# A change to a kernel

A Trainium2 kernel in raw Bass. Each change is traced through the code before it is run; then its result is given, and at the end why.

## The inputs

From the reference program:

~~~python
kernel_name = 'mk_lm_tower_d1_tok_ids256_r4_1c4cf9'
~~~

The reference program's inputs, by name, type and shape:

~~~text
x: int32 [8, 256]
L0_tok_byte_embed: float32 [64, 32]
L0_tok_channel_embed: float32 [4, 32]
L0_tok_start_token: float32 [32]
L0_tok_in_w: float32 [64, 32]
L0_tok_in_b: float32 [64]
L0_tok_conv_w: float32 [6, 64, 64, 3]
L0_tok_conv_b: float32 [6, 64]
L0_tok_pw_w: float32 [6, 64, 64]
L0_tok_pw_b: float32 [6, 64]
L0_tok_out1_w: float32 [64, 64]
L0_tok_out1_b: float32 [64]
L0_tok_out2_w: float32 [64, 64]
L0_tok_out2_b: float32 [64]
L0_attn_Q: float32 [8, 64, 64]
L0_attn_E: float32 [8, 64, 64]
L0_ffn_ln1_w: float32 [64]
L0_ffn_ln2_w: float32 [64]
L0_ffn_wq: float32 [64, 64]
L0_ffn_wk: float32 [32, 64]
L0_ffn_wv: float32 [32, 64]
L0_ffn_wo: float32 [64, 64]
L0_ffn_router_w: float32 [8, 64]
L0_ffn_w1: float32 [8, 170, 64]
L0_ffn_w2: float32 [8, 64, 170]
L0_ffn_w3: float32 [8, 170, 64]
~~~

## The kernel

This version passes the check below. Parts that the changes do not touch are left out, as marked.

~~~python
import concourse.bass as bass
from concourse import mybir
from contextlib import ExitStack
import numpy as np
B, T, C, V, EMB = 8, 256, 64, 64, 32
LAYERS, TAPS, PAD = 6, 3, 64
HEADS = 8
NH, NKV, HD = 4, 2, 16
NE, HID, MAIN = 8, 170, 128
REM = HID - MAIN
PAIRS, TILES, P = 4, 16, 128
CH = NE + NE // 2
NEG = -1e30
ATT_SCALE, FFN_SCALE = 64.0, 16.0
def tower(nc, x, tcn_w, tcn_b, out2_b, emb, in_b, attn_q, attn_e, qkv_w, wo_t, ln1, ln2, router,
          w1m, w1r, w3m, w3r, w2m, w2r, cos_t, sin_t, out):
    f32, f16, bf16, i32 = mybir.dt.float32, mybir.dt.float16, mybir.dt.bfloat16, mybir.dt.int32
    ALU = mybir.AluOpType
    ACT = mybir.ActivationFunctionType
    AX = mybir.AxisListType.X
    NBLK = 3 * LAYERS + LAYERS + 2
    ctx = ExitStack()
    with ctx:
        def sb(name, shape, dt=f32):
            return ctx.enter_context(nc.sbuf_tensor(name, shape, dt))
        def sem(name):
            return ctx.enter_context(nc.semaphore(name))
        bank = [ctx.enter_context(nc.psum_tensor(f"bank{i}", [P, 512], f32)) for i in range(8)]
        NW, NX = NBLK * P, 4 * (PAD + T)
# ... lines 30 to 34 left out
        qkT = early[0:96, 0:TILES * 6 * P // 2].bitcast(bf16).rearrange("p (g n t) -> p g n t", n=6, t=P)
# ... lines 36 to 48 left out
        identb = sb("identb", [P, P], bf16)
        trimul = sb("trimul", [P, 64])
        mask_t = sb("mask_t", [P, 4, P], bf16)
        mask_s = sb("mask_s", [P, 4, P], bf16)
        selh = sb("selh", [3 * NH, NH, P], bf16)
        neghalf = sb("neghalf", [P, 4])
        L = sb("L", [P, TILES, V])
# ... lines 56 to 63 left out
        qwh = sb("qwh", [P, 2, 4, P], f16)
        ew = sb("ew", [P, 4, C])
        sTs = sb("sTs", [P, TILES, P], f16)
        shared = sb("shared", [P, 2 * CH * 512])
        bdT = shared[:, 0:4096].rearrange("p (n u) -> p n u", u=P)
        bdS = shared[:, 4096:8192].rearrange("p (n u) -> p n u", u=P)
        bdM = shared[:, 8192:11264].rearrange("p (b k u) -> p b k u", k=3, u=P)
        om = shared[:, 11264:12288].rearrange("p (a c) -> p a c", a=2)
        hh = shared[:, :].rearrange("p (a j c) -> p a j c", a=2, j=CH)
        qT = sb("qT", [P, 2, 4, 512])
        oT = sb("oT", [P, 2, 4, P])
        xf = sb("xf", [P, TILES, C])
        hx = sb("hx", [P, TILES, C])
# ... lines 77 to 79 left out
        NWO = NH * C + NH
# ... lines 81 to 91 left out
        nmT = sb("nmT", [3 * NH, 2, 2, P], bf16)
# ... lines 93 to 105 left out
        w2s = sb("w2s", [P, NE, C])
        w2x = sb("w2x", [P, NE // 2, P])
        x2 = idx[:, :, :].rearrange("p a b -> p (a b)").bitcast(f32).rearrange("p (g c) -> p g c", c=C)
        fTs = onehot[:, :, :].rearrange("p a b -> p (a b)").bitcast(f16).rearrange("p (g c) -> p g c", c=P)
# ... lines 110 to 114 left out
        sil = qT[:, :, 3, :]
        moe = qst[:, :, :, :, :, :].rearrange("p a b c d e -> p (a b c d e)")[:, 0:2 * 2 * NE * C].bitcast(f32) \
            .rearrange("p (a e c) -> p a e c", a=2, e=NE)
        fin = L
        names = ["ld_tok", "ld_emb", "ld_tcn0", "ld_tcn1", "ld_attn", "ld_ffn", "ld_w1", "ld_w3", "ld_w2", "stored",
# ... lines 120 to 126 left out
                 "nms_ready", "nmT_ps", "nmT_ready", "p2_ps", "exp2_ready", "y_ps", "y_ready", "yT_ps", "yT_ready",
                 "wo_ps", "x2_ready", "ym_ready", "ss_ready", "r2_ready", "fs_ready", "fsplit_ready", "trf_ps", "fTs_ready",
                 "rt_ps", "rexp_in", "rexp_ready", "gate_ready", "a_ps", "b_ps", "sil_ready", "hh_ready", "w2_ps",
                 "mix_ready", "fin_ready", "wts_ready", "w1cast", "wt_zero_low", "wt_zero_high"]
        S = {n: sem(n) for n in names}
        QKV_BANK = (5, 5, 2, 0)
        STACK_B = {0: (6, 7), 1: (8, 9), 2: (10, 11), 4: (12, 13), 5: (14, 15)}
# ... lines 134 to 139 left out
        def _(sp):
# ... lines 141 to 177 left out
            for n, (wm, wr, s) in enumerate(((w1m, w1r, "ld_w1"), (w3m, w3r, "ld_w3"))):
                if n:
                    sp.wait_ge(S["w1cast"], 1)
                for half in range(2):
                    q = slice(64 * half, 64 * half + 64)
                    sp.dma_start(w1s[q, 0:NE, :], wm[:, :, :]).then_inc(S[s], 16)
                    sp.dma_start(w1s[q, NE:CH, :].rearrange("c k (two r) -> c (k two) r", two=2)[:, :, 0:REM],
                                 wr[:, :, :]).then_inc(S[s], 16)
            ov = out.rearrange("(hf p) (tt q) c -> q p hf tt c", hf=2, tt=2)
            for g in range(TILES):
                p_, hf, tt = g // 4, (g // 2) % 2, g % 2
                sp.wait_ge(S["fin_ready"], g + 1)
                sp.dma_start(ov[:, p_, hf, tt, :], fin[:, g, :]).then_inc(S["stored"], 16)
            sp.wait_ge(S["stored"], 16 * TILES)
        @block.gpsimd
        def _(pool):
            n = [0]
            def link(ins):
                n[0] += 1
                ins.then_inc(S["gchain"], 1)
                pool.wait_ge(S["gchain"], n[0])
            made = [0]
            def const(ins):
                made[0] += 1
                ins.then_inc(S["consts"], 1)
                pool.wait_ge(S["consts"], made[0])
            nc.gpsimd.iota(vcol_i[0:64, :], [[0, 1]], base=0, channel_multiplier=1).then_inc(S["bd_zero"], 1)
# ... lines 205 to 317 left out
            third_split(PAIRS - 1)
            for p in range(PAIRS):
                g4 = slice(4 * p, 4 * p + 4)
                link(nc.gpsimd.tensor_tensor(hx[:, g4, :], h[:, g4, :], x2[:, g4, :], ALU.add))
            for g in range(TILES):
                pool.wait_ge(S["mix_ready"], g + 1)
                m = moe[:, g % 2, :, :]
                link(nc.gpsimd.tensor_tensor(m[:, 0:4, :], m[:, 0:4, :], m[:, 4:8, :], ALU.add))
                link(nc.gpsimd.tensor_tensor(m[:, 0:2, :], m[:, 0:2, :], m[:, 2:4, :], ALU.add))
                link(nc.gpsimd.tensor_tensor(m[:, 0, :], m[:, 0, :], m[:, 1, :], ALU.add))
                nc.gpsimd.tensor_tensor(fin[:, g, :], m[:, 0, :], hx[:, g, :], ALU.add).then_inc(S["fin_ready"], 1)
        @block.scalar
        def _(act):
            def conv_gelu(l, gm):
                act.wait_ge(S["conv_ps"], 2 * l + gm + 1)
                if l:
                    act.wait_ge(S["pw_ps"], 2 * (l - 1) + gm + 1)
                nc.scalar.activation(hid1[:, gm, :], bank[gm][:, :], ACT.Gelu,
                                     bias=bt[:, l:l + 1]).then_inc(S["hid_ready"], 1)
# ... lines 337 to 400 left out
            def stacked(g):
                act.wait_ge(S["stk_ps"], g + 1)
                nc.scalar.copy(qkT[:, g, :, :].rearrange("p a b -> p (a b)"),
                               bank[stack_bank(g)][0:96, 0:384].bitcast(bf16)).then_inc(S["stk_ready"], 1)
# ... lines 405 to 435 left out
            def y_rows(b):
                act.wait_ge(S["y_ps"], b + 1)
                if b >= 2:
                    act.wait_ge(S["wo_ps"], 2 * b - 2)
                nc.scalar.copy(yT[:, b % 2, :], bank[7][:, 0:T]).then_inc(S["yT_ready"], 1)
            def f_rows(p, b_):
                act.wait_ge(S["trf_ps"], p + 1)
                nc.scalar.copy(fTs[:, 4 * p:4 * p + 4, :].rearrange("p a b -> p (a b)"),
                               bank[b_][:, 0:256].bitcast(f16)).then_inc(S["fTs_ready"], 1)
            def router_exp(p):
                act.wait_ge(S["rexp_in"], p + 1)
                nc.scalar.activation(lg[:, p % 2, :, :], lg[:, p % 2, :, :], ACT.Exp).then_inc(S["rexp_ready"], 1)
            h_rows(2)
            stacked(4)
            stacked(5)
            for b in range(B + 1):
                if b >= 1:
                    y_rows(b - 1)
                if b in (6, 7):
                    f_rows(b - 6, 1)
                if b in (7, 8):
                    router_exp(b - 7)
                for u in range(3):
                    if u == 1 and b in STACK_B:
                        stacked(STACK_B[b][0])
                    if b < B:
                        probs(b, u)
                if b in STACK_B:
                    stacked(STACK_B[b][1])
                if b == 1:
                    h_rows(3)
            for n in range(PAIRS):
                for j in range(CH):
                    u = CH * n + j
                    if n == 0 and j == 2:
                        f_rows(2, 6)
                    if n == 0 and j == 9:
                        f_rows(3, 6)
                    if n == 1 and j == 3:
                        router_exp(2)
                        router_exp(3)
                    act.wait_ge(S["a_ps"], u + 1)
                    if u >= 2:
                        act.wait_ge(S["hh_ready"], u - 1)
                    nc.scalar.activation(sil[:, u % 2, :], bank[u % 2][:, :], ACT.Silu,
                                         scale=1.0 / FFN_SCALE).then_inc(S["sil_ready"], 1)
        @block.vector
        def _(dve):
            n = [0]
            def link(ins):
                n[0] += 1
                ins.then_inc(S["vchain"], 1)
                dve.wait_ge(S["vchain"], n[0])
            V_ = nc.vector
            V_.memset(Wt[0:64, :, 64:P], 0.0).then_inc(S["wt_zero_high"], 1)
            link(V_.memset(embc[:, :, :], 1.0))
            link(V_.memset(startc[:, :], 1.0))
# ... lines 493 to 529 left out
                    V_.tensor_copy(stat[0:1, 11, 0:1], vcol[0:1, :]).then_inc(S["wts_ready"], 1)
# ... lines 531 to 637 left out
            def exact_parts(p):
                if p >= 2:
                    dve.wait_ge(S["stk_ps"], 4 * (p - 1))
                r6 = rope[:, :, :].rearrange("p a (n e) -> p a n e", e=HD)
                t6 = rot[:, :, :].rearrange("p a (n e) -> p a n e", e=HD)
                d_ = qst[:, p % 2, :, :, :, :]
                link(V_.tensor_copy(d_[:, :, :, 0, :], r6))
                link(V_.tensor_tensor(t6, r6, d_[:, :, :, 0, :], ALU.subtract))
                link(V_.tensor_copy(d_[:, :, 0:4, 3, :], t6[:, :, 0:4, :]))
                link(V_.tensor_copy(d_[:, :, 4:6, 1, :], t6[:, :, 4:6, :]))
                V_.tensor_tensor(d_[:, :, 0:4, 5, :], t6[:, :, 0:4, :], d_[:, :, 0:4, 3, :], ALU.subtract)
                V_.tensor_tensor(d_[:, :, 4:6, 2, :], t6[:, :, 4:6, :], d_[:, :, 4:6, 1, :], ALU.subtract)
                V_.tensor_copy(d_[:, :, 0:4, 1, :], d_[:, :, 0:4, 0, :])
                V_.tensor_copy(d_[:, :, 0:4, 2, :], d_[:, :, 0:4, 0, :])
                V_.tensor_copy(d_[:, :, 0:4, 4, :], d_[:, :, 0:4, 3, :])
                V_.tensor_copy(d_[:, :, 4:6, 3, :], d_[:, :, 4:6, 0, :])
                V_.tensor_copy(d_[:, :, 4:6, 5, :], d_[:, :, 4:6, 0, :])
                V_.tensor_copy(d_[:, :, 4:6, 4, :], d_[:, :, 4:6, 1, :]).then_inc(S["split_ready"], 1)
                dve.wait_ge(S["split_ready"], p + 1)
# ... lines 657 to 713 left out
            def share(g):
                b = g // 2
                dve.wait_ge(S["wo_ps"], g + 1)
                if b >= 2:
                    dve.wait_ge(S["x2_ready"], b - 1)
                link(V_.reciprocal(rec[:, g, :], bank[2][:, NH * C:NWO]))
                V_.tensor_tensor(ym[:, b % 2, g % 2, :, :], bank[2][:, 0:NH * C].rearrange("p (n c) -> p n c", n=NH),
                                 rec[:, g, :].unsqueeze(2).to_broadcast([P, NH, C]), ALU.mult) \
                    .then_inc(S["ym_ready"], 1)
            def rms_square(p):
                g4 = slice(4 * p, 4 * p + 4)
                dve.wait_ge(S["x2_ready"], 2 * p + 2)
                link(V_.tensor_tensor(sqr[:, p % 2, :, :], x2[:, g4, :], x2[:, g4, :], ALU.mult))
                link(V_.tensor_reduce(stat[:, 10, g4], sqr[:, p % 2, :, :], AX, ALU.add))
                V_.tensor_scalar(stat[:, 7, g4], stat[:, 10, g4], 1.0 / C, 1e-6, ALU.mult, ALU.add) \
                    .then_inc(S["ss_ready"], 1)
            def rms_rows(p):
                g4 = slice(4 * p, 4 * p + 4)
                dve.wait_ge(S["r2_ready"], p + 1)
                if p >= 2:
                    dve.wait_ge(S["fsplit_ready"], p - 1)
                V_.tensor_tensor(s2[:, p % 2, :, 0, :], x2[:, g4, :], bc4(stat[:, 8, g4]), ALU.mult) \
                    .then_inc(S["fs_ready"], 1)
            def b8(ap):
                return ap.unsqueeze(2).to_broadcast([P, 4, NE])
            def router_in(p):
                g4 = slice(4 * p, 4 * p + 4)
                dve.wait_ge(S["rt_ps"], p + 1)
                l_ = lg[:, p % 2, :, :]
                ps = bank[1 if p < 2 else 7][:, 0:4 * NE].rearrange("p (a e) -> p a e", a=4)
                link(V_.tensor_reduce(stat[:, 10, g4], ps, AX, ALU.max))
                link(V_.tensor_tensor(l_, ps, b8(stat[:, 10, g4]), ALU.subtract))
                V_.tensor_scalar(l_, l_, 1.0 / FFN_SCALE, None, ALU.mult).then_inc(S["rexp_in"], 1)
            def gates(p):
                g4 = slice(4 * p, 4 * p + 4)
                dve.wait_ge(S["rexp_ready"], p + 1)
# ... lines 750 to 770 left out
            for b in range(B + 1):
# ... lines 772 to 776 left out
                    ln2_d(3)
                if b == 3:
                    exact_parts(3)
                if b in (4, 6, 8):
                    rms_rows((b - 4) // 2)
                if b in (7, 8):
                    router_in(b - 7)
                if b + 1 < B:
                    max_out(b + 1)
                if b == 0:
                    ln2_c(3)
                    exact_parts(2)
                if b >= 1:
                    share(2 * b - 2)
                if b == 2:
                    rotary(3)
                if b in (3, 5, 7):
                    rms_square((b - 3) // 2)
                if b >= 1:
                    share(2 * b - 1)
                if b in (7, 8):
                    gates(b - 7)
            def mix(g):
                dve.wait_ge(S["w2_ps"], g + 1)
                if g >= 2:
                    dve.wait_ge(S["fin_ready"], g - 1)
                V_.tensor_tensor(moe[:, g % 2, :, :], bank[4 + g % 2][:, :].rearrange("p (e c) -> p e c", e=NE),
                                 gate[:, g, :].unsqueeze(2).to_broadcast([P, NE, C]), ALU.mult) \
                    .then_inc(S["mix_ready"], 1)
            for n_ in range(PAIRS + 1):
                for j in range(CH):
                    u = CH * n_ + j
                    if n_ < PAIRS:
                        dve.wait_ge(S["sil_ready"], u + 1)
                        dve.wait_ge(S["b_ps"], u + 1)
                        if n_ >= 2:
                            dve.wait_ge(S["w2_ps"], 4 * (n_ - 1))
                        V_.scalar_tensor_tensor(hh[:, n_ % 2, j, :], bank[2 + u % 2][:, :], 1.0 / FFN_SCALE,
                                                sil[:, u % 2, :], ALU.mult, ALU.mult).then_inc(S["hh_ready"], 1)
                    if n_ == 0 and j == 1:
                        rms_square(PAIRS - 1)
                    if n_ == 0 and j == 4:
                        rms_rows(PAIRS - 1)
                    if n_ == 0 and j == 7:
                        router_in(2)
                    if n_ == 1 and j == 1:
                        router_in(3)
                    if n_ == 1 and j in (4, 7):
                        gates(2 + (j - 4) // 3)
                    if n_ and j % 3 == 2:
                        mix(4 * (n_ - 1) + j // 3)
        @block.tensor
        def _(pe):
            def mm(out_, l_, r_, a, z, skip=False):
                return nc.tensor.matmul(out_, l_, r_, start=a, stop=z, skip_group_check=skip)
            pe.wait_ge(S["embc_ready"], 1)
# ... lines 833 to 836 left out
            for gm in range(2):
                pe.wait_ge(S["onehot_ready"], gm + 1)
                mm(bank[gm][:, :].rearrange("p (b t) -> p b t", b=2)[:, :, 1:T], table[:, :],
                   onehot[:, 2 * gm:2 * gm + 2, 1:T], True, True).then_inc(S["emb_ps"], 1)
            for l in range(LAYERS):
                d = 2 ** l
# ... lines 843 to 955 left out
            def rows(p):
                pe.wait_ge(S["hsplit_ready"], p + 1)
                before = (("logits_read", 2), ("v_ready", 1), ("q_ready", TILES), ("nmT_ready", 3))[p]
                pe.wait_ge(S[before[0]], before[1])
                b_ = bank[QKV_BANK[p]]
                for a in range(4):
                    r = nc.tensor.transpose(b_[:, 64 * a:64 * a + 64].bitcast(f16),
                                            shlB[:, a, :, :].rearrange("p a b -> p (a b)"), ident16[:, :])
                r.then_inc(S["trh_ps"], 1)
            def qkv(p):
                pe.wait_ge(S["hTs_ready"], p + 1)
                if p == 0:
                    pe.wait_ge(S["w1cast"], 1)
                if p == PAIRS - 1:
                    pe.wait_ge(S["nmT_ready"], 4)
                for a in range(4):
                    for w in range(2):
                        r = mm(bank[QKV_BANK[p]][:, P * a:P * a + P], hTs[:, 4 * p + a, :], qkvh[:, w, :], w == 0, w == 1)
                r.then_inc(S["qkv_ps"], 1)
            def stack(g):
                p = g // 4
                pe.wait_ge(S["split_ready"], p + 1)
                if g < 2:
                    pe.wait_ge(S[("bdT_ready", "M_ready")[g]], PAIRS)
                else:
                    pe.wait_ge(S["stk_ready"], g - 1 if g < 6 else g)
                for n_ in range(6):
                    r = nc.tensor.transpose(bank[stack_bank(g)][0:96, 64 * n_:64 * n_ + 64].bitcast(bf16),
                                            qst[:, p % 2, g % 4, n_, :, :].rearrange("p a b -> p (a b)"),
                                            identb[:, :])
                r.then_inc(S["stk_ps"], 1)
            def scores_for_max(b):
                pe.wait_ge(S["stk_ready"], 2 * b + 2)
                for u in range(3):
                    U = 3 * b + u
                    if U == 0:
                        pe.wait_ge(S["consts"], 14)
                        pe.wait_ge(S["q_ready"], TILES)
                    if U == 1:
                        pe.wait_ge(S["om_ready"], TILES)
                    if U >= 2:
                        pe.wait_ge(S["max_ready"], U - 1)
                    o = bank[3 + U % 2]
                    if u == 0:
                        mm(o[:, :], identb[:, :], mask_t[:, :, :].rearrange("p a b -> p (a b)"), True, False)
                        for n_ in range(NH):
                            r = mm(o[:, P * n_:P * n_ + P], qkT[:, 2 * b, n_, :], qkT[:, 2 * b, NH + n_ // 2, :],
                                   False, n_ == NH - 1)
                    else:
                        for i in range(2):
                            n_ = 2 * (u - 1) + i
                            mm(o[:, T * i:T * i + T].rearrange("p (a s) -> p a s", a=2),
                               qkT[:, 2 * b + 1, n_, :], qkT[:, 2 * b:2 * b + 2, NH + n_ // 2, :], True, False)
                            r = mm(o[:, T * i + P:T * i + T], identb[:, :], mask_t[:, 0, :], False, True)
                    r.then_inc(S["p1_ps"], 1)
            def max_rows(b):
                pe.wait_ge(S["nms_ready"], b + 1)
                if b:
                    pe.wait_ge(S["nmT_ready"], b)
                if b == 0:
                    pe.wait_ge(S["stk_ready"], 5)
                if b == 3:
                    pe.wait_ge(S["hTs_ready"], PAIRS)
                if b == 4:
                    pe.wait_ge(S["v_ready"], PAIRS)
                for a in range(2):
                    r = nc.tensor.transpose(bank[0][0:3 * NH, 64 * a:64 * a + 64].bitcast(bf16),
                                            nms[:, b % 2, a, :, :].rearrange("p a b -> p (a b)"), identb[:, :])
                r.then_inc(S["nmT_ps"], 1)
            def scores_shifted(b):
                pe.wait_ge(S["nmT_ready"], b + 1)
                for u in range(3):
                    U = 3 * b + u
                    if U == 0:
                        pe.wait_ge(S["v_ready"], 2)
                    if U == 1:
                        pe.wait_ge(S["o_ready"], TILES)
                    if U >= 2:
                        pe.wait_ge(S["exp2_ready"], U - 1)
                    o = bank[5 + U % 2]
                    if u < 2:
                        for i in range(2):
                            n_ = 2 * u + i
                            ov_ = o[:, T * i:T * i + T].rearrange("p (a s) -> p a s", a=2)
                            mm(ov_, qkT[:, 2 * b, NH + n_ // 2, :], qkT[:, 2 * b:2 * b + 2, n_, :], True, False)
                            mm(ov_, selh[:, n_, :], nmT[:, b % 2, :, :], False, False)
                            r = mm(o[:, T * i:T * i + P], identb[:, :], mask_s[:, 0, :], False, True)
                    else:
                        mm(o[:, :], identb[:, :], mask_s[:, :, :].rearrange("p a b -> p (a b)"), True, False)
                        for n_ in range(NH):
                            ov_ = o[:, P * n_:P * n_ + P]
                            mm(ov_, selh[:, n_, :], nmT[:, b % 2, 1, :], False, False)
                            r = mm(ov_, qkT[:, 2 * b + 1, NH + n_ // 2, :], qkT[:, 2 * b + 1, n_, :],
                                   False, n_ == NH - 1)
                    r.then_inc(S["p2_ps"], 1)
            def values(b):
                pe.wait_ge(S["exp2_ready"], 3 * b + 3)
                pe.wait_ge(S["v_ready"], b // 2 + 1)
                if b == 0:
                    pe.wait_ge(S["h2_ready"], PAIRS)
                else:
                    pe.wait_ge(S["yT_ready"], b)
                for n_ in range(NH):
                    o = bank[7][32 * n_:32 * n_ + 32, 0:T]
                    c0 = T * (n_ % 2)
                    mm(o, vaug[:, 2 * b, n_ // 2, :], pT[:, b % 2, n_ // 2, c0:c0 + T], True, False)
                    r = mm(bank[7][32 * n_:32 * n_ + 32, P:T], vaug[:, 2 * b + 1, n_ // 2, :],
                           pT[:, b % 2, 2, P * n_:P * n_ + P], False, True)
                r.then_inc(S["y_ps"], 1)
            def out_rows(b, a):
                pe.wait_ge(S["yT_ready"], b + 1)
                g = 2 * b + a
                if g:
                    pe.wait_ge(S["ym_ready"], g)
                else:
                    pe.wait_ge(S["v_ready"], 3)
                    pe.wait_ge(S["ld_ffn"], 16 * 16)
                mm(bank[2][:, 0:NWO], yT[:, b % 2, P * a:P * a + P], wo_sb[:, :], True, True) \
                    .then_inc(S["wo_ps"], 1)
            def f_transposed(p, b_):
                pe.wait_ge(S["fsplit_ready"], p + 1)
                if p == 0:
                    pe.wait_ge(S["stk_ready"], TILES)
                elif p == 1:
                    pe.wait_ge(S["rexp_in"], 1)
                elif p == 2:
                    pe.wait_ge(S["exp2_ready"], 3 * B)
                else:
                    pe.wait_ge(S["fTs_ready"], 3)
                for a in range(4):
                    r = nc.tensor.transpose(bank[b_][:, 64 * a:64 * a + 64].bitcast(f16),
                                            shl[:, p % 2, a, :, :].rearrange("p a b -> p (a b)"), ident16[:, :])
                r.then_inc(S["trf_ps"], 1)
            def routed(p, b_):
                pe.wait_ge(S["fTs_ready"], p + 1)
                if p == 2:
                    pe.wait_ge(S["yT_ready"], B)
                if p == 3:
                    pe.wait_ge(S["rexp_in"], p)
                for a in range(4):
                    for w in range(2):
                        r = mm(bank[b_][:, NE * a:NE * a + NE], fTs[:, 4 * p + a, :], rwh[:, w, :], w == 0, w == 1)
                r.then_inc(S["rt_ps"], 1)
# ... lines 1099 to 1119 left out
                if p == PAIRS - 1:
                    stack(s)
            project(TILES - 1)
            scores_for_max(0)
            rows(2)
            stack(4)
            stack(5)
            max_rows(0)
            qkv(2)
            for b in range(B + 1):
                if b + 1 < B:
                    scores_for_max(b + 1)
                if b >= 1:
                    values(b - 1)
                if b in STACK_B:
                    stack(STACK_B[b][0])
                if b in (6, 7):
                    f_transposed(b - 6, 1)
                if b + 1 < B:
                    max_rows(b + 1)
                if b >= 1:
                    out_rows(b - 1, 0)
                if b in (6, 7):
                    routed(b - 6, 1)
                if b < B:
                    scores_shifted(b)
                if b in STACK_B:
                    stack(STACK_B[b][1])
                if b >= 1:
                    out_rows(b - 1, 1)
                if b == 1:
                    rows(3)
                if b == 2:
                    qkv(3)
            def down(g):
                n_ = g // 4
                if g % 4 == 0:
                    pe.wait_ge(S["hh_ready"], CH * (n_ + 1))
                if g == 0:
                    pe.wait_ge(S["ld_w2"], 48)
                if g >= 2:
                    pe.wait_ge(S["mix_ready"], g - 1)
                o = bank[4 + g % 2]
                c = slice(P * (g % 4), P * (g % 4) + P)
                for k in range(NE // 2):
                    mm(o[:, P * k:P * k + P], hh[:, n_ % 2, NE + k, c], w2x[:, k, :], True, False)
                    for i in range(2):
                        e = 2 * k + i
                        r = mm(o[:, C * e:C * e + C], hh[:, n_ % 2, e, c], w2s[:, e, :], False, i == 1)
                r.then_inc(S["w2_ps"], 1)
            for n_ in range(PAIRS + 1):
                for j in range(CH):
                    u = CH * n_ + j
                    if n_ < PAIRS:
                        rhs = fTs[:, 4 * n_:4 * n_ + 4, :].rearrange("p a b -> p (a b)")
                        for w_, b0, read, done in ((w1h, 0, "sil_ready", "a_ps"), (w3h, 2, "hh_ready", "b_ps")):
                            if u == 0:
                                pe.wait_ge(S[("nmT_ready", "", "ym_ready")[b0]], B if b0 == 0 else TILES)
                                pe.wait_ge(S["w1cast"], 2)
                            if u == 1:
                                pe.wait_ge(S[("rexp_in", "", "max_ready")[b0]], 2 if b0 == 0 else 3 * B)
                            if u == 0 or u == CH * n_:
                                pe.wait_ge(S["fTs_ready"], n_ + 1)
                            if u >= 2:
                                pe.wait_ge(S[read], u - 1)
                            for w in range(2):
                                r = mm(bank[b0 + u % 2][:, :], w_[:, w, j, :], rhs, w == 0, w == 1)
                            r.then_inc(S[done], 1)
                    if n_ == 0 and j == 1:
                        f_transposed(2, 6)
                    if n_ == 0 and j == 4:
                        routed(2, 7)
                    if n_ == 0 and j == 8:
                        f_transposed(3, 6)
                    if n_ == 0 and j == 11:
                        routed(3, 7)
                    if n_ and j % 3 == 1:
                        down(4 * (n_ - 1) + j // 3)
def kernel(**inputs):
    import numpy as _np
    import concourse.bacc as _bacc
# ... lines 1201 to 1204 left out
    def cat(*xs):
        return _np.concatenate(xs, axis=1)
# ... lines 1207 to 1216 left out
    scale = _np.repeat(_np.array([0.25] * NH + [1.0] * NKV, _np.float32), HD)[None] / FFN_SCALE
    cos_t = (_np.tile(_np.cos(ang), (1, NH + NKV)) * scale).astype(_np.float32)
    sin_t = (_np.tile(_np.sin(ang) * sign, (1, NH + NKV)) * scale).astype(_np.float32)
# ... lines 1220 to 1234 left out
    for name, v in arrs.items():
        v = _np.ascontiguousarray(v)
        arrays[f"in_{name}_dram"] = v
        args.append(nc.dram_tensor(f"in_{name}_dram", v.shape, _mybir.dt.from_np(v.dtype), kind="ExternalInput").ap())
    args.append(nc.dram_tensor("out_0_dram", (B, T, C), _mybir.dt.float32, kind="ExternalOutput").ap())
# ... lines 1240 to 1243 left out
~~~

## The check

Each version is built for the chip and then run in the instruction-level simulator with its race detector on. The run must end, and the outputs must be finite and agree with the reference within bounds. A version can fail by a data race, a semaphore race, a deadlock, NaN or inf, wrong values, a read of memory that it has not written, or a refusal by the build. The simulator fills memory that was never written with NaN and refuses most reads of bytes that still belong to an earlier tile.

## Change 1, to the kernel above

~~~diff
--- before.py
+++ after.py
@@ -64,12 +64,12 @@
         qwh = sb("qwh", [P, 2, 4, P], f16)
         ew = sb("ew", [P, 4, C])
         sTs = sb("sTs", [P, TILES, P], f16)
-        shared = sb("shared", [P, 2 * CH * 512])
+        shared = sb("shared", [P, 12288])
         bdT = shared[:, 0:4096].rearrange("p (n u) -> p n u", u=P)
         bdS = shared[:, 4096:8192].rearrange("p (n u) -> p n u", u=P)
         bdM = shared[:, 8192:11264].rearrange("p (b k u) -> p b k u", k=3, u=P)
         om = shared[:, 11264:12288].rearrange("p (a c) -> p a c", a=2)
-        hh = shared[:, :].rearrange("p (a j c) -> p a j c", a=2, j=CH)
+        hh = shared[:, 0:2 * 3 * 512].rearrange("p (a j c) -> p a j c", a=2, j=3)
         qT = sb("qT", [P, 2, 4, 512])
         oT = sb("oT", [P, 2, 4, P])
         xf = sb("xf", [P, TILES, C])
@@ -127,7 +127,7 @@
                  "nms_ready", "nmT_ps", "nmT_ready", "p2_ps", "exp2_ready", "y_ps", "y_ready", "yT_ps", "yT_ready",
                  "wo_ps", "x2_ready", "ym_ready", "ss_ready", "r2_ready", "fs_ready", "fsplit_ready", "trf_ps", "fTs_ready",
                  "rt_ps", "rexp_in", "rexp_ready", "gate_ready", "a_ps", "b_ps", "sil_ready", "hh_ready", "w2_ps",
-                 "mix_ready", "fin_ready", "wts_ready", "w1cast", "wt_zero_low", "wt_zero_high"]
+                 "mix_ready", "fin_ready", "wts_ready", "w1cast", "hx_ready", "last_ready", "wt_zero_low", "wt_zero_high"]
         S = {n: sem(n) for n in names}
         QKV_BANK = (5, 5, 2, 0)
         STACK_B = {0: (6, 7), 1: (8, 9), 2: (10, 11), 4: (12, 13), 5: (14, 15)}
@@ -186,7 +186,10 @@
             ov = out.rearrange("(hf p) (tt q) c -> q p hf tt c", hf=2, tt=2)
             for g in range(TILES):
                 p_, hf, tt = g // 4, (g // 2) % 2, g % 2
-                sp.wait_ge(S["fin_ready"], g + 1)
+                if g < TILES - 4:
+                    sp.wait_ge(S["fin_ready"], g + 1)
+                else:
+                    sp.wait_ge(S["last_ready"], g - TILES + 5)
                 sp.dma_start(ov[:, p_, hf, tt, :], fin[:, g, :]).then_inc(S["stored"], 16)
             sp.wait_ge(S["stored"], 16 * TILES)
         @block.gpsimd
@@ -318,8 +321,9 @@
             third_split(PAIRS - 1)
             for p in range(PAIRS):
                 g4 = slice(4 * p, 4 * p + 4)
-                link(nc.gpsimd.tensor_tensor(hx[:, g4, :], h[:, g4, :], x2[:, g4, :], ALU.add))
-            for g in range(TILES):
+                nc.gpsimd.tensor_tensor(hx[:, g4, :], h[:, g4, :], x2[:, g4, :], ALU.add).then_inc(S["hx_ready"], 1)
+                pool.wait_ge(S["hx_ready"], p + 1)
+            for g in range(TILES - 4):
                 pool.wait_ge(S["mix_ready"], g + 1)
                 m = moe[:, g % 2, :, :]
                 link(nc.gpsimd.tensor_tensor(m[:, 0:4, :], m[:, 0:4, :], m[:, 4:8, :], ALU.add))
@@ -451,34 +455,35 @@
             for b in range(B + 1):
                 if b >= 1:
                     y_rows(b - 1)
+                if b in STACK_B:
+                    stacked(STACK_B[b][0])
                 if b in (6, 7):
                     f_rows(b - 6, 1)
                 if b in (7, 8):
                     router_exp(b - 7)
                 for u in range(3):
-                    if u == 1 and b in STACK_B:
-                        stacked(STACK_B[b][0])
+                    if u == 2 and b in STACK_B:
+                        stacked(STACK_B[b][1])
                     if b < B:
                         probs(b, u)
-                if b in STACK_B:
-                    stacked(STACK_B[b][1])
                 if b == 1:
                     h_rows(3)
             for n in range(PAIRS):
-                for j in range(CH):
-                    u = CH * n + j
-                    if n == 0 and j == 2:
-                        f_rows(2, 6)
-                    if n == 0 and j == 9:
-                        f_rows(3, 6)
-                    if n == 1 and j == 3:
-                        router_exp(2)
-                        router_exp(3)
-                    act.wait_ge(S["a_ps"], u + 1)
-                    if u >= 2:
-                        act.wait_ge(S["hh_ready"], u - 1)
-                    nc.scalar.activation(sil[:, u % 2, :], bank[u % 2][:, :], ACT.Silu,
-                                         scale=1.0 / FFN_SCALE).then_inc(S["sil_ready"], 1)
+                for k in range(NE // 2):
+                    for i in range(3):
+                        u = CH * n + 3 * k + i
+                        if (n, k, i) == (0, 0, 2):
+                            f_rows(2, 6)
+                        if (n, k, i) == (1, 1, 1):
+                            f_rows(3, 4)
+                        if (n, k, i) == (2, 1, 2):
+                            router_exp(2)
+                            router_exp(3)
+                        act.wait_ge(S["a_ps"], u + 1)
+                        if u >= 2:
+                            act.wait_ge(S["hh_ready"], u - 1)
+                        nc.scalar.activation(sil[:, u % 2, :], bank[u % 2][:, :], ACT.Silu,
+                                             scale=1.0 / FFN_SCALE).then_inc(S["sil_ready"], 1)
         @block.vector
         def _(dve):
             n = [0]
@@ -740,7 +745,7 @@
                 g4 = slice(4 * p, 4 * p + 4)
                 dve.wait_ge(S["rt_ps"], p + 1)
                 l_ = lg[:, p % 2, :, :]
-                ps = bank[1 if p < 2 else 7][:, 0:4 * NE].rearrange("p (a e) -> p a e", a=4)
+                ps = bank[(1, 1, 7, 4)[p]][:, 0:4 * NE].rearrange("p (a e) -> p a e", a=4)
                 link(V_.tensor_reduce(stat[:, 10, g4], ps, AX, ALU.max))
                 link(V_.tensor_tensor(l_, ps, b8(stat[:, 10, g4]), ALU.subtract))
                 V_.tensor_scalar(l_, l_, 1.0 / FFN_SCALE, None, ALU.mult).then_inc(S["rexp_in"], 1)
@@ -777,54 +782,67 @@
                     ln2_d(3)
                 if b == 3:
                     exact_parts(3)
-                if b in (4, 6, 8):
+                if b in (4, 6):
                     rms_rows((b - 4) // 2)
                 if b in (7, 8):
                     router_in(b - 7)
+                if b >= 1:
+                    share(2 * b - 2)
+                if b == 8:
+                    rms_rows(2)
                 if b + 1 < B:
                     max_out(b + 1)
                 if b == 0:
                     ln2_c(3)
                     exact_parts(2)
-                if b >= 1:
-                    share(2 * b - 2)
                 if b == 2:
                     rotary(3)
+                if 1 <= b < B:
+                    share(2 * b - 1)
                 if b in (3, 5, 7):
                     rms_square((b - 3) // 2)
-                if b >= 1:
-                    share(2 * b - 1)
-                if b in (7, 8):
-                    gates(b - 7)
+                if b == 7:
+                    gates(0)
             def mix(g):
-                dve.wait_ge(S["w2_ps"], g + 1)
-                if g >= 2:
+                dve.wait_ge(S["w2_ps"], 16 * (g // 4) + 12 + g % 4 + 1)
+                if 2 <= g < TILES - 2:
                     dve.wait_ge(S["fin_ready"], g - 1)
-                V_.tensor_tensor(moe[:, g % 2, :, :], bank[4 + g % 2][:, :].rearrange("p (e c) -> p e c", e=NE),
+                V_.tensor_tensor(moe[:, g % 2, :, :], bank[4 + g % 4][:, :].rearrange("p (e c) -> p e c", e=NE),
                                  gate[:, g, :].unsqueeze(2).to_broadcast([P, NE, C]), ALU.mult) \
                     .then_inc(S["mix_ready"], 1)
-            for n_ in range(PAIRS + 1):
-                for j in range(CH):
-                    u = CH * n_ + j
-                    if n_ < PAIRS:
+            def reduce_rows(g):
+                dve.wait_ge(S["mix_ready"], g + 1)
+                dve.wait_ge(S["hx_ready"], PAIRS)
+                link(V_.tensor_reduce(fin[:, g, :], moe[:, g % 2, :, :].rearrange("p e c -> p c e"), AX, ALU.add))
+                V_.tensor_tensor(fin[:, g, :], fin[:, g, :], hx[:, g, :], ALU.add).then_inc(S["last_ready"], 1)
+            share(2 * B - 1)
+            for n_ in range(PAIRS):
+                for k in range(NE // 2):
+                    for i in range(3):
+                        u = CH * n_ + 3 * k + i
                         dve.wait_ge(S["sil_ready"], u + 1)
                         dve.wait_ge(S["b_ps"], u + 1)
-                        if n_ >= 2:
-                            dve.wait_ge(S["w2_ps"], 4 * (n_ - 1))
-                        V_.scalar_tensor_tensor(hh[:, n_ % 2, j, :], bank[2 + u % 2][:, :], 1.0 / FFN_SCALE,
+                        if u >= 6:
+                            dve.wait_ge(S["w2_ps"], 4 * (u // 3 - 1))
+                        V_.scalar_tensor_tensor(hh[:, (u // 3) % 2, i, :], bank[2 + u % 2][:, :], 1.0 / FFN_SCALE,
                                                 sil[:, u % 2, :], ALU.mult, ALU.mult).then_inc(S["hh_ready"], 1)
-                    if n_ == 0 and j == 1:
-                        rms_square(PAIRS - 1)
-                    if n_ == 0 and j == 4:
-                        rms_rows(PAIRS - 1)
-                    if n_ == 0 and j == 7:
-                        router_in(2)
-                    if n_ == 1 and j == 1:
-                        router_in(3)
-                    if n_ == 1 and j in (4, 7):
-                        gates(2 + (j - 4) // 3)
-                    if n_ and j % 3 == 2:
-                        mix(4 * (n_ - 1) + j // 3)
+                        if n_ and 3 * k + i in (1, 2, 3, 4):
+                            mix(4 * (n_ - 1) + 3 * k + i - 1)
+                        if (n_, k, i) == (0, 0, 2):
+                            router_in(2)
+                        if (n_, k, i) == (0, 1, 0):
+                            rms_square(3)
+                        if (n_, k, i) == (0, 2, 0):
+                            rms_rows(3)
+                        if (n_, k, i) == (0, 3, 0):
+                            gates(1)
+                        if (n_, k, i) == (2, 0, 2):
+                            router_in(3)
+                        if (n_, k, i) in ((2, 2, 0), (2, 3, 0)):
+                            gates(k)
+            for g in range(TILES - 4, TILES):
+                mix(g)
+                reduce_rows(g)
         @block.tensor
         def _(pe):
             def mm(out_, l_, r_, a, z, skip=False):
@@ -984,30 +1002,29 @@
                                             qst[:, p % 2, g % 4, n_, :, :].rearrange("p a b -> p (a b)"),
                                             identb[:, :])
                 r.then_inc(S["stk_ps"], 1)
-            def scores_for_max(b):
-                pe.wait_ge(S["stk_ready"], 2 * b + 2)
-                for u in range(3):
-                    U = 3 * b + u
-                    if U == 0:
-                        pe.wait_ge(S["consts"], 14)
-                        pe.wait_ge(S["q_ready"], TILES)
-                    if U == 1:
-                        pe.wait_ge(S["om_ready"], TILES)
-                    if U >= 2:
-                        pe.wait_ge(S["max_ready"], U - 1)
-                    o = bank[3 + U % 2]
-                    if u == 0:
-                        mm(o[:, :], identb[:, :], mask_t[:, :, :].rearrange("p a b -> p (a b)"), True, False)
-                        for n_ in range(NH):
-                            r = mm(o[:, P * n_:P * n_ + P], qkT[:, 2 * b, n_, :], qkT[:, 2 * b, NH + n_ // 2, :],
-                                   False, n_ == NH - 1)
-                    else:
-                        for i in range(2):
-                            n_ = 2 * (u - 1) + i
-                            mm(o[:, T * i:T * i + T].rearrange("p (a s) -> p a s", a=2),
-                               qkT[:, 2 * b + 1, n_, :], qkT[:, 2 * b:2 * b + 2, NH + n_ // 2, :], True, False)
-                            r = mm(o[:, T * i + P:T * i + T], identb[:, :], mask_t[:, 0, :], False, True)
-                    r.then_inc(S["p1_ps"], 1)
+            def scores_for_max(b, u):
+                pe.wait_ge(S["stk_ready"], 2 * b + (1 if u == 0 else 2))
+                U = 3 * b + u
+                if U == 0:
+                    pe.wait_ge(S["consts"], 14)
+                    pe.wait_ge(S["q_ready"], TILES)
+                if U == 1:
+                    pe.wait_ge(S["om_ready"], TILES)
+                if U >= 2:
+                    pe.wait_ge(S["max_ready"], U - 1)
+                o = bank[3 + U % 2]
+                if u == 0:
+                    mm(o[:, :], identb[:, :], mask_t[:, :, :].rearrange("p a b -> p (a b)"), True, False)
+                    for n_ in range(NH):
+                        r = mm(o[:, P * n_:P * n_ + P], qkT[:, 2 * b, n_, :], qkT[:, 2 * b, NH + n_ // 2, :],
+                               False, n_ == NH - 1)
+                else:
+                    for i in range(2):
+                        n_ = 2 * (u - 1) + i
+                        mm(o[:, T * i:T * i + T].rearrange("p (a s) -> p a s", a=2),
+                           qkT[:, 2 * b + 1, n_, :], qkT[:, 2 * b:2 * b + 2, NH + n_ // 2, :], True, False)
+                        r = mm(o[:, T * i + P:T * i + T], identb[:, :], mask_t[:, 0, :], False, True)
+                r.then_inc(S["p1_ps"], 1)
             def max_rows(b):
                 pe.wait_ge(S["nms_ready"], b + 1)
                 if b:
@@ -1022,32 +1039,31 @@
                     r = nc.tensor.transpose(bank[0][0:3 * NH, 64 * a:64 * a + 64].bitcast(bf16),
                                             nms[:, b % 2, a, :, :].rearrange("p a b -> p (a b)"), identb[:, :])
                 r.then_inc(S["nmT_ps"], 1)
-            def scores_shifted(b):
+            def scores_shifted(b, u):
                 pe.wait_ge(S["nmT_ready"], b + 1)
-                for u in range(3):
-                    U = 3 * b + u
-                    if U == 0:
-                        pe.wait_ge(S["v_ready"], 2)
-                    if U == 1:
-                        pe.wait_ge(S["o_ready"], TILES)
-                    if U >= 2:
-                        pe.wait_ge(S["exp2_ready"], U - 1)
-                    o = bank[5 + U % 2]
-                    if u < 2:
-                        for i in range(2):
-                            n_ = 2 * u + i
-                            ov_ = o[:, T * i:T * i + T].rearrange("p (a s) -> p a s", a=2)
-                            mm(ov_, qkT[:, 2 * b, NH + n_ // 2, :], qkT[:, 2 * b:2 * b + 2, n_, :], True, False)
-                            mm(ov_, selh[:, n_, :], nmT[:, b % 2, :, :], False, False)
-                            r = mm(o[:, T * i:T * i + P], identb[:, :], mask_s[:, 0, :], False, True)
-                    else:
-                        mm(o[:, :], identb[:, :], mask_s[:, :, :].rearrange("p a b -> p (a b)"), True, False)
-                        for n_ in range(NH):
-                            ov_ = o[:, P * n_:P * n_ + P]
-                            mm(ov_, selh[:, n_, :], nmT[:, b % 2, 1, :], False, False)
-                            r = mm(ov_, qkT[:, 2 * b + 1, NH + n_ // 2, :], qkT[:, 2 * b + 1, n_, :],
-                                   False, n_ == NH - 1)
-                    r.then_inc(S["p2_ps"], 1)
+                U = 3 * b + u
+                if U == 0:
+                    pe.wait_ge(S["v_ready"], 2)
+                if U == 1:
+                    pe.wait_ge(S["o_ready"], TILES)
+                if U >= 2:
+                    pe.wait_ge(S["exp2_ready"], U - 1)
+                o = bank[5 + U % 2]
+                if u < 2:
+                    for i in range(2):
+                        n_ = 2 * u + i
+                        ov_ = o[:, T * i:T * i + T].rearrange("p (a s) -> p a s", a=2)
+                        mm(ov_, qkT[:, 2 * b, NH + n_ // 2, :], qkT[:, 2 * b:2 * b + 2, n_, :], True, False)
+                        mm(ov_, selh[:, n_, :], nmT[:, b % 2, :, :], False, False)
+                        r = mm(o[:, T * i:T * i + P], identb[:, :], mask_s[:, 0, :], False, True)
+                else:
+                    mm(o[:, :], identb[:, :], mask_s[:, :, :].rearrange("p a b -> p (a b)"), True, False)
+                    for n_ in range(NH):
+                        ov_ = o[:, P * n_:P * n_ + P]
+                        mm(ov_, selh[:, n_, :], nmT[:, b % 2, 1, :], False, False)
+                        r = mm(ov_, qkT[:, 2 * b + 1, NH + n_ // 2, :], qkT[:, 2 * b + 1, n_, :],
+                               False, n_ == NH - 1)
+                r.then_inc(S["p2_ps"], 1)
             def values(b):
                 pe.wait_ge(S["exp2_ready"], 3 * b + 3)
                 pe.wait_ge(S["v_ready"], b // 2 + 1)
@@ -1081,7 +1097,7 @@
                 elif p == 2:
                     pe.wait_ge(S["exp2_ready"], 3 * B)
                 else:
-                    pe.wait_ge(S["fTs_ready"], 3)
+                    pe.wait_ge(S["mix_ready"], 1)
                 for a in range(4):
                     r = nc.tensor.transpose(bank[b_][:, 64 * a:64 * a + 64].bitcast(f16),
                                             shl[:, p % 2, a, :, :].rearrange("p a b -> p (a b)"), ident16[:, :])
@@ -1091,7 +1107,7 @@
                 if p == 2:
                     pe.wait_ge(S["yT_ready"], B)
                 if p == 3:
-                    pe.wait_ge(S["rexp_in"], p)
+                    pe.wait_ge(S["mix_ready"], 5)
                 for a in range(4):
                     for w in range(2):
                         r = mm(bank[b_][:, NE * a:NE * a + NE], fTs[:, 4 * p + a, :], rwh[:, w, :], w == 0, w == 1)
@@ -1120,81 +1136,96 @@
                 if p == PAIRS - 1:
                     stack(s)
             project(TILES - 1)
-            scores_for_max(0)
+            scores_for_max(0, 0)
+            scores_for_max(0, 1)
             rows(2)
             stack(4)
+            scores_for_max(0, 2)
             stack(5)
+            qkv(2)
             max_rows(0)
-            qkv(2)
             for b in range(B + 1):
                 if b + 1 < B:
-                    scores_for_max(b + 1)
+                    scores_for_max(b + 1, 0)
+                    scores_for_max(b + 1, 1)
                 if b >= 1:
                     values(b - 1)
+                if b + 1 < B:
+                    scores_for_max(b + 1, 2)
                 if b in STACK_B:
                     stack(STACK_B[b][0])
                 if b in (6, 7):
                     f_transposed(b - 6, 1)
+                if b < B:
+                    scores_shifted(b, 0)
+                if b >= 1:
+                    out_rows(b - 1, 0)
+                if b < B:
+                    scores_shifted(b, 1)
+                if b in (6, 7):
+                    routed(b - 6, 1)
                 if b + 1 < B:
                     max_rows(b + 1)
-                if b >= 1:
-                    out_rows(b - 1, 0)
-                if b in (6, 7):
-                    routed(b - 6, 1)
-                if b < B:
-                    scores_shifted(b)
                 if b in STACK_B:
                     stack(STACK_B[b][1])
+                if b < B:
+                    scores_shifted(b, 2)
                 if b >= 1:
                     out_rows(b - 1, 1)
                 if b == 1:
                     rows(3)
                 if b == 2:
                     qkv(3)
-            def down(g):
-                n_ = g // 4
-                if g % 4 == 0:
-                    pe.wait_ge(S["hh_ready"], CH * (n_ + 1))
-                if g == 0:
+            def down(n_, k, t_):
+                v = 4 * n_ + k
+                pe.wait_ge(S["hh_ready"], 3 * (v + 1))
+                if v == 0:
                     pe.wait_ge(S["ld_w2"], 48)
-                if g >= 2:
-                    pe.wait_ge(S["mix_ready"], g - 1)
-                o = bank[4 + g % 2]
-                c = slice(P * (g % 4), P * (g % 4) + P)
+                if v == 0 and t_ >= 2:
+                    pe.wait_ge(S["fTs_ready"] if t_ == 2 else S["rexp_in"], 3)
+                if n_ and k == 0:
+                    pe.wait_ge(S["mix_ready"], 4 * (n_ - 1) + t_ + 1)
+                if t_ == 0 and n_ in (1, 2) and k == 0:
+                    pe.wait_ge(S["fTs_ready"] if n_ == 1 else S["rexp_in"], PAIRS)
+                o = bank[4 + t_]
+                c = slice(P * t_, P * t_ + P)
+                mm(o[:, P * k:P * k + P], hh[:, v % 2, 2, c], w2x[:, k, :], True, False)
+                for i in range(2):
+                    e = 2 * k + i
+                    r = mm(o[:, C * e:C * e + C], hh[:, v % 2, i, c], w2s[:, e, :], False, i == 1)
+                r.then_inc(S["w2_ps"], 1)
+            for n_ in range(PAIRS):
+                rhs = fTs[:, 4 * n_:4 * n_ + 4, :].rearrange("p a b -> p (a b)")
+                pe.wait_ge(S["fTs_ready"], n_ + 1)
                 for k in range(NE // 2):
-                    mm(o[:, P * k:P * k + P], hh[:, n_ % 2, NE + k, c], w2x[:, k, :], True, False)
-                    for i in range(2):
-                        e = 2 * k + i
-                        r = mm(o[:, C * e:C * e + C], hh[:, n_ % 2, e, c], w2s[:, e, :], False, i == 1)
-                r.then_inc(S["w2_ps"], 1)
-            for n_ in range(PAIRS + 1):
-                for j in range(CH):
-                    u = CH * n_ + j
-                    if n_ < PAIRS:
-                        rhs = fTs[:, 4 * n_:4 * n_ + 4, :].rearrange("p a b -> p (a b)")
+                    for i in range(3):
+                        v = 4 * n_ + k
+                        u = 3 * v + i
+                        j = 2 * k + i if i < 2 else NE + k
                         for w_, b0, read, done in ((w1h, 0, "sil_ready", "a_ps"), (w3h, 2, "hh_ready", "b_ps")):
                             if u == 0:
-                                pe.wait_ge(S[("nmT_ready", "", "ym_ready")[b0]], B if b0 == 0 else TILES)
+                                pe.wait_ge(S["nmT_ready" if b0 == 0 else "ym_ready"], B if b0 == 0 else TILES)
                                 pe.wait_ge(S["w1cast"], 2)
                             if u == 1:
-                                pe.wait_ge(S[("rexp_in", "", "max_ready")[b0]], 2 if b0 == 0 else 3 * B)
-                            if u == 0 or u == CH * n_:
-                                pe.wait_ge(S["fTs_ready"], n_ + 1)
+                                pe.wait_ge(S["rexp_in" if b0 == 0 else "max_ready"], 2 if b0 == 0 else 3 * B)
                             if u >= 2:
                                 pe.wait_ge(S[read], u - 1)
                             for w in range(2):
                                 r = mm(bank[b0 + u % 2][:, :], w_[:, w, j, :], rhs, w == 0, w == 1)
                             r.then_inc(S[done], 1)
-                    if n_ == 0 and j == 1:
-                        f_transposed(2, 6)
-                    if n_ == 0 and j == 4:
-                        routed(2, 7)
-                    if n_ == 0 and j == 8:
-                        f_transposed(3, 6)
-                    if n_ == 0 and j == 11:
-                        routed(3, 7)
-                    if n_ and j % 3 == 1:
-                        down(4 * (n_ - 1) + j // 3)
+                        if u == 0:
+                            f_transposed(2, 6)
+                        if u == 2:
+                            routed(2, 7)
+                        if (n_, k, i) == (1, 0, 2):
+                            f_transposed(3, 4)
+                        if (n_, k, i) == (2, 0, 2):
+                            routed(3, 4)
+                        if v:
+                            for t_ in ((0,), (1,), (2, 3))[i]:
+                                down((v - 1) // 4, (v - 1) % 4, t_)
+            for t_ in range(4):
+                down(PAIRS - 1, NE // 2 - 1, t_)
 def kernel(**inputs):
     import numpy as _np
     import concourse.bacc as _bacc
~~~

### Trace

1. The hunks, in order.
- `shared` keeps 12288 columns under another spelling; `hh` shrinks to 2 slots of 3 x 512 (columns 0:3072).
- Semaphores `hx_ready`, `last_ready` are new.
- sp: the last four stores wait on `last_ready`.
- Pool: the hx adds increment `hx_ready`; the fin loop stops at g = 11.
- ACT: `stacked` calls move; the FFN loop is indexed (n, k, i); `f_rows(3, 4)` and the `router_exp` calls move.
- DVE: `router_in(3)` reads bank 4; `share`, `rms_rows(2)`, `gates(1)` move; `mix` uses banks 4..7; `reduce_rows` is new; the hh loop is re-indexed.
- PE: `scores_for_max` and `scores_shifted` take u and are interleaved; `qkv(2)` precedes `max_rows(0)`; `down` runs per (n, k, t) into bank 4+t.

2. Space: 2*CH*512 = 2*12*512 = 12288, so `shared` does not grow. The `bdM` and `om` views still end inside it.

3. Do the three engines agree on the unit order? PE takes u = 12n+3k+i with j = 2k+i for i < 2 and NE+k for i = 2. ACT and DVE use the same u, and DVE writes `hh[:, (u // 3) % 2, i, :]`. `down` reads slot v%2, index 2 with `w2x[:, k]` and indices 0, 1 with `w2s[:, 2k+i]`. For k = 1 the units are j = 2, 3, 9: experts 2, 3 and remainder pair 1. They agree.

4. Is an hh slot overwritten before its reader ends? Each v adds 4 to `w2_ps`. At u = 6 the wait is 4: `down(0,0,0..3)` is complete. At u = 27 it is 32, v = 7 complete. At u = 45 it is 56, v = 13 complete. Each is v-2, the previous owner of the slot. `down` reads only after `hh_ready` reaches 3*(v+1). Closed both ways.

5. Does `mix` read a complete bank? It waits on 16*(g//4)+12+g%4+1. For g = 0 that is 13, `down(0,3,0)`; for g = 6, 31, `down(1,3,2)`; for g = 15, 64, the last. These are the exact increments that end k = 3.

6. Accumulation across k: each k starts with `start=True` over columns 128k..128k+127, then adds two 64-column halves. The Trainium skill's PSUM page says the flag clears written-bits over the bank, not data. The columns of earlier k are complete, so losing their bits is harmless; the halves being accumulated were set by the same k's first matmul.

7. First use of banks 4..7 by `down`.
- Bank 4 last held U = 23 of the max scores; PE waited for `max_ready` 24 at u = 1.
- Bank 5 last held U = 22 shifted; `f_transposed(2, 6)` at u = 0 waits for `exp2_ready` 24, which covers bank 6 as well.
- `down(0,0,2)` waits for `fTs_ready` 3, so ACT has read bank 6.
- `down(0,0,3)` waits for `rexp_in` 3; `router_in(2)` links its PSUM reads before that increment. `routed(2, 7)` itself waits for `yT_ready` 8.

8. Bank 4 borrowed twice. `f_transposed(3, 4)` is at u = 14, after `down(0,3,0)` at u = 12, and waits for `mix_ready` 1. The next writer, `down(1,0,0)` at u = 15, waits for `fTs_ready` 4. `routed(3, 4)` at u = 26 follows `down(1,3,0)` at u = 24 and waits for `mix_ready` 5, DVE's read of that group. `down(2,0,0)` waits for `rexp_in` 4. No bank sharing remains unordered.

9. Can those waits stop progress? PE at u = 15 has already issued its a and b matmuls, so ACT finishes silu 15 (it needs `hh_ready` 14) and reaches `f_rows(3, 4)` before waiting for `a_ps` 17. DVE runs mix(0) after hh 13, and `w2_ps` 13 was issued at PE u = 12. hh 15 needs `w2_ps` 16, issued at PE u = 14. `down(1,0,3)` at u = 17 needs mix(3), which follows hh 16; PE 16 was issued. At u = 26, `router_in(3)` waits for `rt_ps` 4, issued there after `mix_ready` 5 from DVE u = 25. ACT's `router_exp` at u = 29 needs `rexp_in` 4 from u = 26, and `gates(2)` at u = 30 follows. The body of `gates` is partly left out; mix(8) at n = 3 comes far later. No cycle here.

10. The tail. mix(12) waits for `fin_ready` 11 and mix(13) for 12, Pool's last count, so both moe slots are free. mix(14) and mix(15) skip that wait; their predecessor in the slot is the reduce of g-2 on DVE itself, closed by `link`. `reduce_rows` waits for its own `mix_ready` and `hx_ready` 4, links the reduce, then adds in place. The view "p c e" reduces over the last axis, e, giving 64 columns: the right sum. sp waits for `last_ready` 1..4 for g = 12..15. Dropping hx from `link` leaves gchain consistent because the counter advances only in `link`, and Pool waits on `hx_ready` before reading hx.

11. Router buffers: `lg` slot 1 is rewritten by `router_in(3)` at n = 2, while `gates(1)` reads it at (0,3,0), earlier on DVE after `rexp_ready` 2. Slot 0 was consumed by `gates(0)` at b = 7, before `router_in(2)`.

12. Attention interleave, b = 1. PE: scores_for_max(2,0), (2,1), values(0), (2,2), stack(8), scores_shifted(1,0), out_rows(0,0), scores_shifted(1,1), max_rows(2), stack(9), scores_shifted(1,2), out_rows(0,1), rows(3). ACT's stacked(8) precedes probs(1,0) and stacked(9) precedes probs(1,2), matching PE. scores_for_max(2,0) uses only tile 4, hence `stk_ready` 5 suffices.

13. Suspicion: does `share(2b-2)` ahead of `max_out(b+1)` deadlock? share(0) needs `wo_ps` 1, issued after scores_for_max(2,2), which needs `max_ready` 7. If that increment came only from `max_out`, there would be a cycle. A separate `row_max` exists, and lines 772 to 776 at the loop head are left out, as are both bodies; the printed text does not show the cycle.

14. Prologue: rows(2) and stack(4) now precede scores_for_max(0,2). A cycle would need DVE to wait for `p1_ps` 3 before feeding `hsplit_ready` 3 or `split_ready` 2. That DVE order lies in left-out lines and remains open.

15. End of attention: `rms_rows(2)` follows share(14), which needs `x2_ready` 6 only. share(15) runs before the hh loop, and PE at u = 0 waits for `ym_ready` 16 after issuing out_rows(7,1). `rms_square(3)` comes after share(15). Progress holds.

16. No printed line yields a fault. The riskiest new access is the borrowing of bank 4 in the middle of the FFN, closed by `pe.wait_ge(S["fTs_ready"] if n_ == 1 else S["rexp_in"], PAIRS)` with the two `mix_ready` waits. The leftover risk is a deadlock through the unseen DVE order of steps 13 and 14. A pass is forecast.

Verdict before the run: it passes the check (chance of passing: 77 in 100).

### Result

The version passed the check.

## Why change 1 passed

A near version failed with a semaphore race:

~~~text
SemaphoreRace: DVE (I-2014) increments semaphore 196:fin_ready from 12 to 13 and is not ordered after SP (I-118)'s wait for it >= 12, which can be met by Pool (I-449) (incremented it to 12) and also by this update: on hardware the wait may pass after either.
~~~

From that version to this one:

~~~diff
--- before.py
+++ after.py
@@ -128,5 +128,5 @@
                  "wo_ps", "x2_ready", "ym_ready", "ss_ready", "r2_ready", "fs_ready", "fsplit_ready", "trf_ps", "fTs_ready",
                  "rt_ps", "rexp_in", "rexp_ready", "gate_ready", "a_ps", "b_ps", "sil_ready", "hh_ready", "w2_ps",
-                 "mix_ready", "fin_ready", "wts_ready", "w1cast", "hx_ready", "wt_zero_low", "wt_zero_high"]
+                 "mix_ready", "fin_ready", "wts_ready", "w1cast", "hx_ready", "last_ready", "wt_zero_low", "wt_zero_high"]
         S = {n: sem(n) for n in names}
         QKV_BANK = (5, 5, 2, 0)
@@ -187,5 +187,8 @@
             for g in range(TILES):
                 p_, hf, tt = g // 4, (g // 2) % 2, g % 2
-                sp.wait_ge(S["fin_ready"], g + 1)
+                if g < TILES - 4:
+                    sp.wait_ge(S["fin_ready"], g + 1)
+                else:
+                    sp.wait_ge(S["last_ready"], g - TILES + 5)
                 sp.dma_start(ov[:, p_, hf, tt, :], fin[:, g, :]).then_inc(S["stored"], 16)
             sp.wait_ge(S["stored"], 16 * TILES)
@@ -803,5 +806,5 @@
             def mix(g):
                 dve.wait_ge(S["w2_ps"], 16 * (g // 4) + 12 + g % 4 + 1)
-                if g >= 2:
+                if 2 <= g < TILES - 2:
                     dve.wait_ge(S["fin_ready"], g - 1)
                 V_.tensor_tensor(moe[:, g % 2, :, :], bank[4 + g % 4][:, :].rearrange("p (e c) -> p e c", e=NE),
@@ -812,5 +815,5 @@
                 dve.wait_ge(S["hx_ready"], PAIRS)
                 link(V_.tensor_reduce(fin[:, g, :], moe[:, g % 2, :, :].rearrange("p e c -> p c e"), AX, ALU.add))
-                V_.tensor_tensor(fin[:, g, :], fin[:, g, :], hx[:, g, :], ALU.add).then_inc(S["fin_ready"], 1)
+                V_.tensor_tensor(fin[:, g, :], fin[:, g, :], hx[:, g, :], ALU.add).then_inc(S["last_ready"], 1)
             share(2 * B - 1)
             for n_ in range(PAIRS):
~~~

The tail splits the final sums between two engines. Pool finishes tiles 0 to 11 and DVE finishes 12 to 15, so the place most easily broken is the count that tells SP and `mix` which tiles are done.

In the near version DVE's `reduce_rows` also incremented `fin_ready`. `mix(12)` waits only for `fin_ready` 11, so DVE's increment was not ordered behind Pool's twelfth, nor behind SP's wait for 12. The message names exactly this: DVE takes `fin_ready` from 12 to 13 while SP's wait for 12 can be met by Pool or by DVE. If DVE came first (not run), SP could store `fin[:, 11, :]` early. `mix(13)` could also overwrite the moe slot that Pool still reads for tile 11.

The passing version gives each semaphore one producer. Pool takes `fin_ready` to 12. DVE takes `last_ready` to 4, and SP reads it with `sp.wait_ge(S["last_ready"], g - TILES + 5)`, values 1 to 4. `if 2 <= g < TILES - 2` must go along, since `mix(14)` would otherwise wait for a 13 that Pool never produces. Its slot is freed by DVE's own linked reduce of tile 12. The rule behind the message: an increment that a `wait_ge` did not count, and that can meet it in place of one that it counted, must be ordered after that wait or after the increments that the wait counted.

On a chip. No chip run of this version is shown, and a pass in the simulator leaves that open.

The trace in hindsight. The forecast was right. Step 10 decided the tail: it counted `fin_ready` to 12 and `last_ready` 1 to 4, and closed moe reuse for tiles 14 and 15. It did not ask whether one semaphore with two producers would be unsafe, and step 16 ranked the bank 4 borrowing as the riskiest place instead.
Step 15 is false in "which needs `x2_ready` 6 only": `share(14)` also waits for `wo_ps` 15 through `dve.wait_ge(S["wo_ps"], g + 1)`. Progress still holds, because PE issues `out_rows(7, 0)` for that count.
Steps 13 and 14 rested on left-out DVE lines; the pass settles their deadlock doubts for the simulated build. Step 11 leans on `gates`, whose body is partly left out.

To carry over. When part of a loop's output moves to a second engine, check whether both engines increment the semaphore that the consumer counts; after splitting it, recheck every remaining wait against the old semaphore's new final count.
